# Tail of the feature MLP: halved evacuation of the turned second-layer sum, and matmul order in the last bank

A Trainium2 kernel in raw Bass, reviewed for correctness before it was run.

## The reference

~~~python
import numpy as np
import jax
import jax.numpy as jnp
def _softmax(x, axis=-1):
    return jax.nn.softmax(x, axis=axis)
def _gelu(x):
    return jax.nn.gelu(x, approximate=True)
def _silu(x):
    return jax.nn.silu(x)
def _sigmoid(x):
    return jax.nn.sigmoid(x)
def _layernorm(x, axis=-1, eps=1e-05):
    m = jnp.mean(x, axis=axis, keepdims=True)
    v = jnp.var(x, axis=axis, keepdims=True)
    return (x - m) / jnp.sqrt(v + eps)
def _scatter_add(tgt, idx, src, axis=0):
    return tgt.at[idx].add(src)
def _segment_sum(src, seg, n):
    return jax.ops.segment_sum(src, seg, n)
kernel_name = 'mk_rec_standalone_d1_rec_r8_39ea29'
def setup_inputs(seed: int=0):
    np.random.seed(seed)
    _w = jnp.asarray
    def _rec_inputs():
        import jax
        import jax.numpy as jnp
        _rk = jax.random.key(seed)
        r_features = jax.random.uniform(jax.random.fold_in(_rk, 1), (512, 2, 5128), jnp.float32, 0.0, 1)
        r_stm = 0.00782532 + 1.00527 * jax.random.normal(jax.random.fold_in(_rk, 2), (512, 2, 1), jnp.float32)
        return (r_features, r_stm)
    r_features, r_stm = _rec_inputs()
    def _L0_rec_setup():
        import jax, jax.numpy as jnp
        import numpy as np
        B, P, NUM_FEATURES, M = (512, 2, 5128, 512)
        key = jax.random.key(seed)
        ks = jax.random.split(key, 8)
        return {'features': jax.random.uniform(ks[0], (B, P, NUM_FEATURES), dtype=jnp.float32), 'stm': jax.random.normal(ks[1], (B, P, 1), dtype=jnp.float32), 'W_ft': jax.random.normal(ks[2], (M, NUM_FEATURES), dtype=jnp.float32) * 0.01, 'b_ft': jax.random.normal(ks[3], (M,), dtype=jnp.float32) * 0.01, 'W1': jax.random.normal(ks[4], (32, 2 * M), dtype=jnp.float32) * 0.05, 'b1': jax.random.normal(ks[5], (32,), dtype=jnp.float32) * 0.05, 'W2': jax.random.normal(ks[6], (1, 32), dtype=jnp.float32) * 0.1, 'b2': jax.random.normal(ks[7], (1,), dtype=jnp.float32) * 0.1}
    _L0_rec_all = _L0_rec_setup()
    _L0_rec_in = {k: v for k, v in _L0_rec_all.items() if k in ('W_ft', 'b_ft', 'W1', 'b1', 'W2', 'b2')}
    del _L0_rec_all
    return {'r_features': r_features, 'r_stm': r_stm, 'L0_rec_W_ft': _L0_rec_in['W_ft'], 'L0_rec_b_ft': _L0_rec_in['b_ft'], 'L0_rec_W1': _L0_rec_in['W1'], 'L0_rec_b1': _L0_rec_in['b1'], 'L0_rec_W2': _L0_rec_in['W2'], 'L0_rec_b2': _L0_rec_in['b2']}
def reference(r_features, r_stm, L0_rec_W_ft, L0_rec_b_ft, L0_rec_W1, L0_rec_b1, L0_rec_W2, L0_rec_b2):
    import jax
    import jax.numpy as jnp
    def _L0_rec_ref(features, stm, W_ft, b_ft, W1, b1, W2, b2):
        import jax, jax.numpy as jnp
        import numpy as np
        B, P, NUM_FEATURES, M = (512, 2, 5128, 512)
        w = jnp.einsum('bpf,mf->bpm', features, W_ft) + b_ft
        accumulator = stm * w
        l1_x = jnp.clip(accumulator, 0.0, 1.0).reshape(features.shape[0], -1)
        l2_x = jnp.clip(l1_x @ W1.T + b1, 0.0, 1.0)
        return l2_x @ W2.T + b2
    y = _L0_rec_ref(r_features, r_stm, L0_rec_W_ft, L0_rec_b_ft, L0_rec_W1, L0_rec_b1, L0_rec_W2, L0_rec_b2)
    return y
_drawn_inputs = setup_inputs
def setup_inputs(seed=0):
    import zlib
    import numpy as np
    out = dict(_drawn_inputs(seed))
    spreads = {}
    factors = {'L0_rec_b_ft': 2.8}
    for name, (base, spread) in spreads.items():
        noise = np.random.default_rng([zlib.crc32(name.encode()), seed]).standard_normal(out[name].shape)
        drawn = base * np.exp(spread * noise) if base else spread * noise
        out[name] = jnp.asarray(drawn.astype(out[name].dtype))
    for name, factor in factors.items():
        out[name] = (out[name] * factor).astype(out[name].dtype)
    return out
~~~

## The kernel before

This version passed the check below.

~~~python
import concourse.bass as bass
from concourse import mybir
from contextlib import ExitStack
def feature_mlp_kernel(
    nc: bass.Bass,
    wx: bass.AP,
    b_ft: bass.AP,
    stm: bass.AP,
    w1: bass.AP,
    b1: bass.AP,
    w2b2: bass.AP,
    fold: bass.AP,
    out: bass.AP,
):
    fp32 = mybir.dt.float32
    fp32r = mybir.dt.float32r
    bf16 = mybir.dt.bfloat16
    ALU = mybir.AluOpType
    ACT = mybir.ActivationFunctionType
    P = 128
    F, COLS = wx.shape
    M = b_ft.shape[0] * b_ft.shape[1]
    ROWS = stm.shape[1]
    BATCH = ROWS // 2
    N = 512
    MT = M // P
    HALVES = ROWS // N
    BANKS = MT * HALVES
    LAST = BANKS - 1
    H2 = w1.shape[2]
    BT = BATCH // P
    TILES = F // P
    REST = F - TILES * P
    RING = 5
    GROUPS = TILES // RING
    CLOSING = 4
    REST_PARTS = 3
    QUAD = 32
    WARM_UPS = 7
    W0 = N
    X0 = (0, N + M)
    assert COLS == M + ROWS and TILES == GROUPS * RING and BATCH == N and REST <= QUAD
    assert CLOSING < RING
    ctx = ExitStack()
    with ctx:
        def sb(name, shape, dt=fp32):
            return ctx.enter_context(nc.sbuf_tensor(name, shape, dt))
        def sem(name):
            return ctx.enter_context(nc.semaphore(name))
        raw = sb("raw", [P, RING, COLS])
        high = sb("high", [P, RING, COLS], fp32r)
        low = sb("low", [P, RING, COLS], fp32r)
        rest_raw = sb("rest_raw", [REST_PARTS * QUAD, COLS])
        rest = sb("rest", [REST_PARTS * QUAD, COLS], fp32r)
        warm = sb("warm", [P, 1, P], bf16)
        b_ft_sb = sb("b_ft_sb", [P, MT])
        stm_sb = sb("stm_sb", [P, ROWS])
        w1_raw = sb("w1_raw", [P, BANKS, H2])
        w1_split = sb("w1_split", [P, BANKS, 2, H2], fp32r)
        b1_sb = sb("b1_sb", [2 * H2, 1])
        fold_sb = sb("fold_sb", [2 * H2, H2])
        w2b2_sb = sb("w2b2_sb", [P, 1, H2 + 1])
        scaled = sb("scaled", [P, BANKS, N])
        positive = sb("positive", [P, LAST, N])
        l1_high = sb("l1_high", [P, LAST, N], fp32r)
        l1_low = sb("l1_low", [P, LAST, N], fp32r)
        l1_last = sb("l1_last", [P, N])
        l2_turned = sb("l2_turned", [2 * H2, N])
        l2 = sb("l2", [P, BT, H2 + 1])
        weighted = sb("weighted", [P, BT, H2 + 1])
        y = sb("y", [P, BT])
        acc = [ctx.enter_context(nc.psum_tensor(f"acc{b}", [P, N], fp32)) for b in range(BANKS)]
        l2_acc_turned = acc[0][0:2 * H2, :]
        l2_acc = acc[1][:, 0:BT * H2].rearrange("p (t n) -> p t n", t=BT)
        warm_ready = sem("warm_ready")
        raw_loaded = [sem(f"raw_loaded{s}") for s in range(RING)]
        first_x_loaded = sem("first_x_loaded")
        first_w_loaded = sem("first_w_loaded")
        first_x_high = sem("first_x_high")
        first_w_high = sem("first_w_high")
        first_low = sem("first_low")
        rest_cleared = sem("rest_cleared")
        rest_loaded = sem("rest_loaded")
        rest_high_ready = sem("rest_high_ready")
        rest_ready = sem("rest_ready")
        high_ready = sem("high_ready")
        low_ready = sem("low_ready")
        tile_used = sem("tile_used")
        constants_loaded = sem("constants_loaded")
        constants_set = sem("constants_set")
        w1_high_ready = sem("w1_high_ready")
        w1_ready = sem("w1_ready")
        bank_done = sem("bank_done")
        scaled_ready = sem("scaled_ready")
        positive_ready = sem("positive_ready")
        l1_high_ready = sem("l1_high_ready")
        l1_ready = sem("l1_ready")
        l1_last_ready = sem("l1_last_ready")
        l2_turned_done = sem("l2_turned_done")
        l2_turned_ready = sem("l2_turned_ready")
        l2_done = sem("l2_done")
        l2_ready = sem("l2_ready")
        weighted_ready = sem("weighted_ready")
        y_ready = sem("y_ready")
        stored = sem("stored")
        CONSTANTS = 6
        CONSTANTS_SET = 2
        def tile_rows(tile):
            return wx[bass.ds(tile * P, P), :]
        block = ctx.enter_context(nc.Block())
        @block.sync
        def _(sp):
            for a, b, loaded in ((X0[0], W0 + P, first_x_loaded), (W0 + P, X0[1], first_w_loaded),
                                 (X0[1], COLS, raw_loaded[0])):
                sp.dma_start(raw[:, 0, a:b], wx[0:P, a:b]).then_inc(loaded, 16)
            sp.wait_ge(rest_cleared, 1)
            for part in range(REST_PARTS):
                sp.dma_start(rest_raw[part * QUAD:part * QUAD + REST, :], wx[TILES * P:F, :])\
                  .then_inc(rest_loaded, 16)
            for slot in range(1, RING):
                sp.dma_start(raw[:, slot, :], tile_rows(slot)).then_inc(raw_loaded[slot], 16)
            with sp.Fori(1, GROUPS) as g:
                for slot in range(RING):
                    sp.wait_ge(low_ready, (g - 1) * RING + slot + 1)
                    sp.dma_start(raw[:, slot, :], tile_rows(g * RING + slot)).then_inc(raw_loaded[slot], 16)
            sp.wait_ge(y_ready, 1)
            sp.dma_start(out.rearrange("(p t) o -> p (t o)", t=BT), y[:, :]).then_inc(stored, 16)
            sp.wait_ge(stored, 16)
        @block.gpsimd
        def _(pool):
            pool.memset(rest_raw[:, :], 0.0).then_inc(rest_cleared, 1)
            pool.memset(l2[:, :, H2:H2 + 1], 1.0).then_inc(constants_set, 1)
            pool.wait_ge(low_ready, 3)
            pool.dma_start(b_ft_sb[:, :], b_ft).then_inc(constants_loaded, 16)
            pool.dma_start(stm_sb[:, :], stm.to_broadcast([P, ROWS])).then_inc(constants_loaded, 16)
            pool.dma_start(w1_raw[:, :, :], w1).then_inc(constants_loaded, 16)
            pool.dma_start(b1_sb[0:H2, :], b1).then_inc(constants_loaded, 16)
            pool.dma_start(fold_sb[:, :], fold).then_inc(constants_loaded, 16)
            pool.dma_start(w2b2_sb[:, 0, :], w2b2.to_broadcast([P, H2 + 1])).then_inc(constants_loaded, 16)
        @block.scalar
        def _(act):
            def split_high(slot, a=0, b=COLS):
                return act.activation(high[:, slot, a:b], raw[:, slot, a:b], ACT.Copy)
            act.wait_ge(first_x_loaded, 16)
            split_high(0, X0[0], X0[0] + N).then_inc(first_x_high, 1)
            act.wait_ge(raw_loaded[0], 16)
            split_high(0, X0[1], X0[1] + N).then_inc(high_ready, 1)
            act.wait_ge(rest_loaded, 16 * REST_PARTS)
            act.activation(rest[:, :], rest_raw[:, :], ACT.Copy).then_inc(rest_high_ready, 1)
            for slot in range(1, RING):
                act.wait_ge(raw_loaded[slot], 16)
                split_high(slot).then_inc(high_ready, 1)
            with act.Fori(1, GROUPS) as g:
                for slot in range(RING):
                    act.wait_ge(raw_loaded[slot], g * 16 + 16)
                    act.wait_ge(tile_used, (g - 1) * RING + slot + 1)
                    split_high(slot).then_inc(high_ready, 1)
            act.wait_ge(constants_loaded, 16 * CONSTANTS)
            act.activation(w1_split[:, :, 0, :], w1_raw[:, :, :], ACT.Copy).then_inc(w1_high_ready, 1)
            for bank in range(LAST):
                act.wait_ge(scaled_ready, bank + 1)
                act.activation(positive[:, bank, :], scaled[:, bank, :], ACT.Relu).then_inc(positive_ready, 1)
            act.wait_ge(l2_turned_done, 1)
            act.wait_ge(constants_set, CONSTANTS_SET)
            act.activation(l2_turned[:, :], l2_acc_turned, ACT.Identity, bias=b1_sb[:, :]).then_inc(l2_turned_ready, 1)
        @block.vector
        def _(dve):
            def split_low(slot, a=0, b=COLS):
                return dve.tensor_tensor(low[:, slot, a:b], raw[:, slot, a:b],
                                         high[:, slot, a:b].bitcast(fp32), ALU.subtract)
            dve.memset(warm[:, :, :], 0.0).then_inc(warm_ready, 1)
            dve.memset(b1_sb[H2:2 * H2, :], 0.0).then_inc(constants_set, 1)
            dve.wait_ge(first_x_loaded, 16)
            dve.tensor_copy(high[:, 0, W0:W0 + P], raw[:, 0, W0:W0 + P]).then_inc(first_w_high, 1)
            dve.wait_ge(first_w_loaded, 16)
            dve.tensor_copy(high[:, 0, W0 + P:W0 + M], raw[:, 0, W0 + P:W0 + M]).then_inc(first_w_high, 1)
            dve.wait_ge(first_x_high, 1)
            split_low(0, X0[0], X0[0] + N).then_inc(first_low, 1)
            dve.wait_ge(first_w_high, 2)
            split_low(0, W0, W0 + M).then_inc(first_low, 1)
            dve.wait_ge(high_ready, 1)
            split_low(0, X0[1], X0[1] + N).then_inc(low_ready, 1)
            dve.wait_ge(rest_high_ready, 1)
            for part, a, b in ((1, W0, W0 + M), (2, X0[0], X0[0] + N), (2, X0[1], X0[1] + N)):
                rows = slice(part * QUAD, (part + 1) * QUAD)
                dve.tensor_tensor(rest[rows, a:b], rest_raw[rows, a:b],
                                  rest[rows, a:b].bitcast(fp32), ALU.subtract).then_inc(rest_ready, 1)
            for slot in range(1, RING):
                dve.wait_ge(high_ready, slot + 1)
                split_low(slot).then_inc(low_ready, 1)
            with dve.Fori(1, GROUPS) as g:
                for slot in range(RING):
                    dve.wait_ge(high_ready, g * RING + slot + 1)
                    split_low(slot).then_inc(low_ready, 1)
            dve.wait_ge(constants_loaded, 16 * CONSTANTS)
            dve.wait_ge(w1_high_ready, 1)
            dve.tensor_tensor(w1_split[:, :, 1, :], w1_raw[:, :, :], w1_split[:, :, 0, :].bitcast(fp32),
                              ALU.subtract).then_inc(w1_ready, 1)
            for bank in range(BANKS):
                half, m = divmod(bank, MT)
                dve.wait_ge(bank_done, bank + 1)
                dve.scalar_tensor_tensor(scaled[:, bank, :], acc[bank][:, :], b_ft_sb[:, m:m + 1],
                                         stm_sb[:, half * N:(half + 1) * N], ALU.add, ALU.mult)\
                   .then_inc(scaled_ready, 1)
                dve.wait_ge(scaled_ready, bank + 1)
                if bank == LAST:
                    continue
                dve.tensor_scalar(l1_high[:, bank, :], scaled[:, bank, :], 0.0, 1.0, ALU.max, ALU.min)\
                   .then_inc(l1_high_ready, 1)
                dve.wait_ge(positive_ready, bank + 1)
                dve.wait_ge(l1_high_ready, bank + 1)
                dve.scalar_tensor_tensor(l1_low[:, bank, :], positive[:, bank, :], 1.0,
                                         l1_high[:, bank, :].bitcast(fp32), ALU.min, ALU.subtract)\
                   .then_inc(l1_ready, 1)
            for a in range(0, N, N // 2):
                dve.tensor_scalar(l1_last[:, a:a + N // 2], scaled[:, LAST, a:a + N // 2], 0.0, 1.0,
                                  ALU.max, ALU.min).then_inc(l1_last_ready, 1)
            dve.wait_ge(l2_done, 1)
            dve.wait_ge(constants_set, CONSTANTS_SET)
            dve.tensor_scalar(l2[:, :, 0:H2], l2_acc, 0.0, 1.0, ALU.max, ALU.min).then_inc(l2_ready, 1)
            dve.wait_ge(l2_ready, 1)
            dve.tensor_tensor(weighted[:, :, :], l2[:, :, :], w2b2_sb[:, :, :].to_broadcast([P, BT, H2 + 1]),
                              ALU.mult).then_inc(weighted_ready, 1)
            dve.wait_ge(weighted_ready, 1)
            dve.reduce_sum(y[:, :], weighted[:, :, :], axis=mybir.AxisListType.X).then_inc(y_ready, 1)
        @block.tensor
        def _(pe):
            def product(bank, w, x, start=False, stop=False):
                half, m = divmod(bank, MT)
                return pe.matmul(acc[bank][:, :], w[:, W0 + m * P:W0 + (m + 1) * P],
                                 x[:, X0[half]:X0[half] + N], start=start, stop=stop)
            def feature_tile(slot):
                for m in range(MT):
                    for x in (high, low):
                        for half in range(HALVES):
                            product(half * MT + m, high[:, slot, :], x[:, slot, :])
                    for half in range(HALVES):
                        last = product(half * MT + m, low[:, slot, :], high[:, slot, :])
                return last
            pe.wait_ge(warm_ready, 1)
            for _ in range(WARM_UPS):
                pe.matmul(acc[BANKS - 1][:, :], warm[:, 0, :], warm[:, :, :].to_broadcast([P, N // P, P]), start=True, stop=True)
            pe.wait_ge(first_x_high, 1)
            for m in range(MT):
                if m < 2:
                    pe.wait_ge(first_w_high, m + 1)
                product(m, high[:, 0, :], high[:, 0, :], start=True)
            pe.wait_ge(first_low, 1)
            for m in range(MT):
                product(m, high[:, 0, :], low[:, 0, :])
            pe.wait_ge(first_low, 2)
            for m in range(MT):
                product(m, low[:, 0, :], high[:, 0, :])
            pe.wait_ge(high_ready, 1)
            for m in range(MT):
                product(MT + m, high[:, 0, :], high[:, 0, :], start=True)
                product(MT + m, low[:, 0, :], high[:, 0, :])
            pe.wait_ge(low_ready, 1)
            for m in range(MT):
                last = product(MT + m, high[:, 0, :], low[:, 0, :])
            last.then_inc(tile_used, 1)
            pe.wait_ge(rest_ready, 3)
            for bank in range(BANKS):
                product(bank, rest[:, :], rest[:, :])
            for slot in range(1, RING):
                pe.wait_ge(low_ready, slot + 1)
                feature_tile(slot).then_inc(tile_used, 1)
            with pe.Fori(1, GROUPS - 1) as g:
                for slot in range(RING):
                    pe.wait_ge(low_ready, g * RING + slot + 1)
                    feature_tile(slot).then_inc(tile_used, 1)
            for slot in range(RING - CLOSING):
                pe.wait_ge(low_ready, (GROUPS - 1) * RING + slot + 1)
                feature_tile(slot).then_inc(tile_used, 1)
            def second_layer(bank, l1, ready):
                pe.wait_ge(ready, bank + 1)
                return pe.matmul(l2_acc_turned, w1_split[:, bank, :, :].rearrange("p s n -> p (s n)"),
                                 l1[:, bank, :], start=bank == 0 and l1 is l1_high,
                                 stop=bank == LAST - 1 and l1 is l1_low)
            for bank in range(BANKS):
                for slot in range(RING - CLOSING, RING):
                    if bank == 0:
                        pe.wait_ge(low_ready, (GROUPS - 1) * RING + slot + 1)
                    follows = bank >= 1 and slot == RING - 1
                    if follows:
                        if bank == 1:
                            pe.wait_ge(w1_ready, 1)
                        second_layer(bank - 1, l1_high, l1_high_ready)
                    product(bank, high[:, slot, :], high[:, slot, :])
                    product(bank, high[:, slot, :], low[:, slot, :])
                    if follows:
                        turned = second_layer(bank - 1, l1_low, l1_ready)
                        if bank == LAST:
                            turned.then_inc(l2_turned_done, 1)
                    last = product(bank, low[:, slot, :], high[:, slot, :], stop=slot == RING - 1)
                last.then_inc(bank_done, 1)
            pe.wait_ge(constants_loaded, 16 * CONSTANTS)
            pe.wait_ge(l2_turned_ready, 1)
            for t in range(BT):
                pe.matmul(l2_acc[:, t, :], l2_turned[:, t * P:(t + 1) * P], fold_sb[:, :], start=t == 0, stop=False)
            for t in range(BT):
                if t % (BT // 2) == 0:
                    pe.wait_ge(l1_last_ready, 2 * t // BT + 1)
                last = pe.matmul(l2_acc[:, t, :], l1_last[:, t * P:(t + 1) * P], w1_raw[:, LAST, :],
                                 start=False, stop=t == BT - 1)
            last.then_inc(l2_done, 1)
def kernel(r_features, r_stm, L0_rec_W_ft, L0_rec_b_ft, L0_rec_W1, L0_rec_b1, L0_rec_W2, L0_rec_b2):
    import numpy as np
    import concourse.bacc as bacc
    from concourse.bass_utils import run_bass_kernel_spmd
    x, s, w_ft, b_ft, w1, b1, w2, b2 = (np.asarray(a) for a in (
        r_features, r_stm, L0_rec_W_ft, L0_rec_b_ft, L0_rec_W1, L0_rec_b1, L0_rec_W2, L0_rec_b2))
    batch, sides, features = x.shape
    m = w_ft.shape[0]
    p = 128
    t = batch // p
    x_t = x.reshape(p, t, sides, features).transpose(3, 2, 1, 0).reshape(features, sides * batch)
    stm = s.reshape(p, t, sides).transpose(2, 1, 0).reshape(1, sides * batch)
    arrays = {
        "wx": np.concatenate([x_t[:, :batch], w_ft.T, x_t[:, batch:]], axis=1),
        "b_ft": b_ft.reshape(m // p, p).T,
        "stm": stm,
        "w1": w1.reshape(w1.shape[0], sides * m // p, p).transpose(2, 1, 0),
        "b1": b1.reshape(-1, 1),
        "w2b2": np.concatenate([w2, b2.reshape(1, 1)], axis=1),
        "fold": np.tile(np.eye(w1.shape[0], dtype=np.float32), (2, 1)),
    }
    arrays = {name: np.ascontiguousarray(a) for name, a in arrays.items()}
    nc = bacc.Bacc("TRN2", target_bir_lowering=False, num_devices=1)
    args = [nc.dram_tensor(name, a.shape, mybir.dt.from_np(a.dtype), kind="ExternalInput").ap()
            for name, a in arrays.items()]
    out = nc.dram_tensor("y_out", (batch, 1), mybir.dt.float32, kind="ExternalOutput").ap()
    feature_mlp_kernel(nc, *args, out)
    r = run_bass_kernel_spmd(nc, [arrays], core_ids=[0])
    return r.results[0]["y_out"]
~~~

## The change

The change shortens the dependent chain at the end of the kernel. For the last bank, the closing second-layer matmul moves one product earlier, so the scalar engine can evacuate the turned sum while the tensor engine still has two feature products to run. The evacuation itself is done in two halves of 256 columns, each with its own increment. The folding matmuls of the first two batch tiles can then start while the second half is still being written.

~~~diff
--- before.py
+++ after.py
@@ -161,9 +161,11 @@
                 act.wait_ge(scaled_ready, bank + 1)
                 act.activation(positive[:, bank, :], scaled[:, bank, :], ACT.Relu).then_inc(positive_ready, 1)
             act.wait_ge(l2_turned_done, 1)
             act.wait_ge(constants_set, CONSTANTS_SET)
-            act.activation(l2_turned[:, :], l2_acc_turned, ACT.Identity, bias=b1_sb[:, :]).then_inc(l2_turned_ready, 1)
+            for a in range(0, N, N // 2):
+                act.activation(l2_turned[:, a:a + N // 2], l2_acc_turned[:, a:a + N // 2], ACT.Identity,
+                               bias=b1_sb[:, :]).then_inc(l2_turned_ready, 1)
         @block.vector
         def _(dve):
             def split_low(slot, a=0, b=COLS):
                 return dve.tensor_tensor(low[:, slot, a:b], raw[:, slot, a:b],
@@ -286,18 +288,22 @@
                         if bank == 1:
                             pe.wait_ge(w1_ready, 1)
                         second_layer(bank - 1, l1_high, l1_high_ready)
                     product(bank, high[:, slot, :], high[:, slot, :])
-                    product(bank, high[:, slot, :], low[:, slot, :])
+                    if bank < LAST:
+                        product(bank, high[:, slot, :], low[:, slot, :])
                     if follows:
                         turned = second_layer(bank - 1, l1_low, l1_ready)
                         if bank == LAST:
                             turned.then_inc(l2_turned_done, 1)
+                    if bank == LAST:
+                        product(bank, high[:, slot, :], low[:, slot, :])
                     last = product(bank, low[:, slot, :], high[:, slot, :], stop=slot == RING - 1)
                 last.then_inc(bank_done, 1)
             pe.wait_ge(constants_loaded, 16 * CONSTANTS)
-            pe.wait_ge(l2_turned_ready, 1)
             for t in range(BT):
+                if t % (BT // 2) == 0:
+                    pe.wait_ge(l2_turned_ready, 2 * t // BT + 1)
                 pe.matmul(l2_acc[:, t, :], l2_turned[:, t * P:(t + 1) * P], fold_sb[:, :], start=t == 0, stop=False)
             for t in range(BT):
                 if t % (BT // 2) == 0:
                     pe.wait_ge(l1_last_ready, 2 * t // BT + 1)
~~~

## The check

The check is the build for the chip, then a run in the instruction-level simulator with its race detector on. The run must end, and the outputs must be finite and agree with the reference within bounds. The ways it can end:

A. it passes
B. a data race: two accesses to the same memory (SBUF, PSUM or DRAM) that nothing orders, a PSUM bank conflict among them
C. a semaphore race: a wait that different increments can meet, or an increment or clear that is not ordered with a wait and can change what the wait sees
D. deadlock or hang: instructions wait on each other for ever, whether the build finds the cycle, the simulator stops, or the run times out
E. NaN or inf turns up in an output or on the way
F. wrong values: finite, but they differ from the reference by more than the check allows
G. a read of memory that was never written or still holds another tile's data, or an access out of bounds
H. the build refuses the kernel: no space, an operand or instruction that the hardware rules do not allow, or a check of the builder such as low-precision accumulation
I. the chip stops the program with an error

## The review, before the run

The sizes are N = 512, BT = 4, P = 128, BANKS = 8, LAST = 7, H2 = 32, RING = 5 and CLOSING = 4.

**Split evacuation against the fold matmuls.** ACT writes `l2_turned[:, a:a + N // 2]` for a = 0 and a = 256, one increment each, so `l2_turned_ready` ends at 2. PE waits at t = 0 for 2·0//4 + 1 = 1 and at t = 2 for 2·2//4 + 1 = 2. Tiles t = 0 and 1 read columns 0–255, the first half. Tiles t = 2 and 3 read columns 256–511, the second half. No tile crosses the boundary. PE may read the first half while ACT writes the second, but the bytes are disjoint. `l1_last` already used this pattern with DVE and `l1_last_ready`.

**Semaphore.** Only ACT increments `l2_turned_ready`, from one in-order queue, so a value of 1 can only mean the first half. The semaphore is outside every loop with a back edge and is never cleared.

**PSUM banks.** The new overlap is ACT reading the second half of `l2_acc_turned` (`acc[0]`) while PE writes `l2_acc` (`acc[1]`). Each `acc` tensor is [128, 512] fp32, which is 2 KiB per partition and so one whole bank. The Trainium skill's "PSUM — Partial Sum Buffer" page places collisions within one bank and quadrant, so two banks are safe. PE's remaining products and DVE's last read of a feature sum use `acc[7]`.

**Reuse of `acc[1]`.** DVE's read of `acc[1]` increments `scaled_ready` to 2. ACT waits for `scaled_ready` up to 7 before the evacuation, and PE waits for ACT's first half before the `start=t == 0` matmul. The first increment already carries that order. PE's own `l1_high_ready` waits carry it too.

**Accumulation in `acc[1]`.** `start` is set only at t = 0. It clears the bank's bits over all four quadrants, because the output has 128 partitions. Tiles 1–3 overwrite their own columns, and the `w1_raw` matmuls add. A wait between t = 1 and t = 2 changes nothing, since PE writes nothing else there.

**Reordered last bank.** At bank 7, slot 4 the order is now `l1_high` layer, high·high, `l1_low` layer with `l2_turned_done`, high·low, then low·high with `stop`. At slots 1–3 `follows` is false and the three products keep their order. Bank 7 gets each product exactly once, because `if bank < LAST` and `if bank == LAST` exclude each other. Other banks are unchanged.

**Completeness when `l2_turned_done` fires.** The increment is on `second_layer(6, l1_low, ...)`, which is the last write to `acc[0]` and the one with `stop` true. The delayed product writes only `acc[7]`. `bank_done` still comes from the final low·high product.

**Deadlock.** PE now waits for `l1_ready` ≥ 7 one product earlier. That needs `bank_done` ≥ 7, already issued at the end of bank 6, and `positive_ready` ≥ 7, which needs `scaled_ready` ≥ 7. Neither depends on the delayed product. DVE's wait for `bank_done` 8 follows its seventh `l1_ready` increment, so there is no cycle.

**Uninitialised reads and operands.** Both evacuations read all 64 rows of `b1_sb`, ordered by the `constants_loaded` and `constants_set` waits ahead of the loop. The halves cover all 512 columns of `l2_turned`. Shapes are [64, 256] on both sides, fp32, with a [64, 1] bias, so the build has nothing new to refuse.

**Numerics.** The same terms are added in `acc[7]`, with the second and third kinds still in the same relative order. The bias step is elementwise, so halving it changes no value.

The place deserving least trust is the first `l2_turned_ready` wait, since PE now enters `acc[1]` with ACT still at work. The disjoint columns and separate banks close it.

A 96%, B 1.5%, C 0.5%, D 0.5%, E 0.2%, F 0.5%, G 0.3%, H 0.4%, I 0.1%.

Forecast: A

## The result

The version passed the check.

## Which parts matter

Each of these was run through the same check:

- the change without its part at lines 165 to 165 (from `act.activation(l2_turned[:, :], l2_acc_turned, ACT.Identity, bias=b1_s`) of the kernel before: deadlocked ("DeadlockException: Deadlock detected! / simulate(): machine quiescent with 29 timeline(s) still parked — deadlock: /   core 0 I-135: parked on SemWait { wait: SyncWait { sync_type: semaphore, id: 133, ant_name: Some("y_ready"), wait_mode: sem_ge_imm, wait_value: Some(1), wait_reg: None }, receive_overhead_ns: 0 }")
- the change without its part at lines 290 to 290 (from `product(bank, high[:, slot, :], low[:, slot, :])`) of the kernel before: passed the check
- the change without its part at lines 298 to 300 (from `pe.wait_ge(l2_turned_ready, 1)`) of the kernel before: failed with a data race ("RaceCondition: Single-core race (core 0) / READ(l2_turned) without proper synchronization with prior op WRITE(l2_turned) which is Activation instruction #52, but this READ is only synchronized with Activation instructions through #51. / Prior Instruction I-223 : ACT Activation out=[dt.float32@l2_turned_set+256:[[512, 64], [1, 256]]] in=[dt.float32@acc0_set+256:[[512, 64], [1, 256]], dt.float32@b1_sb_set:[[1, 64], [1, 1]], 1, 0] func=ActivationFunctionType.Identity  update:S[l2_turned_ready]++1")

## Why

The change holds because each half of `l2_turned` has its own increment, and each fold matmul waits for the half it reads.

**The split evacuation.** ACT runs the `Identity` activation for a = 0 and a = 256, and each one ends in `.then_inc(l2_turned_ready, 1)`. PE runs `pe.wait_ge(l2_turned_ready, 2 * t // BT + 1)` at t = 0 and t = 2, for the values 1 and 2. Tiles 0 and 1 read columns 0–255, and tiles 2 and 3 read columns 256–511. ACT alone increments the semaphore, in program order, so 1 can only mean the first half.

Two of the runs break this pairing, one from each side.

- **Old wait kept, two activations.** With `pe.wait_ge(l2_turned_ready, 1)` as the only wait, the run failed with a race on `l2_turned`. The tool names the write as Activation #52, with its output at `l2_turned_set+256` and 256 columns wide, which is the second half. The read was ordered "only" through #51. The first matmul in code order that touches those columns is t = 2. The message does not say which tile it caught.
- **Single activation kept, two waits.** Here the run deadlocked. In code order, the activation is the last instruction of the ACT stream and raises the semaphore to 1. PE's wait for 2 stands before the third fold matmul, ahead of the matmul that increments `l2_done`. DVE's wait on `l2_done` stands ahead of the `y_ready` increment, and SP's wait on `y_ready` stands ahead of the store. PE therefore waits for an increment that no instruction makes, DVE waits for PE, and SP waits for DVE. The one parked wait that is printed, `y_ready`, is the far end of this chain and not its origin.

**The overlap of ACT and PE.** While ACT reads the second half of `acc[0]`, PE may write `acc[1]`. Each `acc` tensor is 128 × 512 fp32, one whole bank, so the two engines use different banks. The earlier contents of `acc[1]` were consumed before DVE raised `scaled_ready` to 2. ACT waits for that semaphore up to 7 before it evacuates, so even the first `l2_turned_ready` increment carries the order.

**The reordered last bank.** `l2_turned_done` sits on the final `second_layer` matmul, which is the last write to `acc[0]` before ACT reads it. The product that now follows writes only `acc[7]`. `if bank < LAST` and `if bank == LAST` exclude each other, so bank 7 gets high·low once per closing slot. Because `second_layer` writes another bank, the order of additions within `acc[7]` is unchanged.

**What the passing partial run says.** Without the guard at line 290, the old unconditional product stays and the new `if bank == LAST` product stays too. Bank 7 then adds high·low twice for each of the four closing slots, which is 512 of the 5128 features. That version passed. The code shows that the changed kernel counts the term once, but the check's bounds do not see this duplication, so its pass is not proof of the count. A plausible reason is that `low` is a rounding residual and small. No size of `low` is printed.

**Not settled.** Leaving out only the added `if bank == LAST` product, so that bank 7 loses its closing high·low terms, was not run. Firing `l2_turned_done` one matmul too early was not run. Whether the change saves time was not measured.

## On a chip

The Trainium skill's "PSUM — Partial Sum Buffer" page says that two engines on one bank and quadrant at once raise a collision error; the new ACT and PE overlap avoids this because `acc[0]` and `acc[1]` are in different banks. Nothing shown covers the real fp32r products or any time gained on a chip.

## The review in hindsight

The forecast was right. The deciding step was the pairing of halves with waits: "Tiles t = 2 and 3 read columns 256–511, the second half", with ACT as the only incrementer. The race and deadlock runs confirm that both sides of that pairing are needed.

The first `l2_turned_ready` wait was named as the place of least trust, because PE enters `acc[1]` with ACT still at work, and it was closed by the disjoint columns and separate banks, which agrees with the pass.

The claim "Bank 7 gets each product exactly once, because `if bank < LAST` and `if bank == LAST` exclude each other" is correct from the code. The review had to settle it that way, since the run that counted high·low twice in bank 7 also passed. It did not ask how large such an error would have to be before the check noticed.

## What to carry to other kernels

When one producer instruction is split into pieces with an increment each, recount every wait on that semaphore: a wait left at the old value raced here, and waits raised without the split deadlocked. Match each consumer's column range to the piece its wait value stands for. When a term is moved between two guarded places, prove from the guards that it runs once; here a residual product counted twice still passed the check.
